# A change to a kernel

A Trainium2 kernel in raw Bass. Each change is traced through the code before it is run; then its result is given, and at the end why.

## The inputs

The reference program's inputs, by name, type and shape:

~~~text
dense_ctx: float32 [512, 16]
ids: int32 [512, 32]
tbl_0: float32 [1250, 32]
tbl_1: float32 [125000, 32]
tbl_2: float32 [125000, 32]
tbl_3: float32 [125000, 32]
tbl_4: float32 [12500, 32]
tbl_5: float32 [12500, 32]
tbl_6: float32 [1250, 32]
tbl_7: float32 [1250, 32]
tbl_8: float32 [125000, 32]
tbl_9: float32 [12500, 32]
tbl_10: float32 [12500, 32]
tbl_11: float32 [125000, 32]
tbl_12: float32 [12500, 32]
tbl_13: float32 [1000, 32]
tbl_14: float32 [125000, 32]
tbl_15: float32 [1000, 32]
tbl_16: float32 [12500, 32]
tbl_17: float32 [125000, 32]
tbl_18: float32 [1000, 32]
tbl_19: float32 [12500, 32]
tbl_20: float32 [1000, 32]
tbl_21: float32 [1000, 32]
tbl_22: float32 [1000, 32]
tbl_23: float32 [1000, 32]
tbl_24: float32 [1250, 32]
tbl_25: float32 [1000, 32]
tbl_26: float32 [1250, 32]
tbl_27: float32 [1000, 32]
tbl_28: float32 [1000, 32]
tbl_29: float32 [1000, 32]
tbl_30: float32 [1250, 32]
tbl_31: float32 [1250, 32]
W_top1: float32 [272, 512]
b_top1: float32 [512]
W_top2: float32 [512, 256]
b_top2: float32 [256]
W_top3: float32 [256, 1]
L0_rec_filter_0: float32 [1, 1024, 128]
L0_rec_filter_1: float32 [1, 4096, 128]
~~~

## The kernel

This version passes the check below.

~~~python
from contextlib import ExitStack
import numpy as np
import concourse.bass as bass
from concourse import mybir
F32 = mybir.dt.float32
F32R = mybir.dt.float32r
I32 = mybir.dt.int32
U32 = mybir.dt.uint32
ALU = mybir.AluOpType
ACT = mybir.ActivationFunctionType
AX = mybir.AxisListType
B, F, D, N, DENSE = 512, 32, 32, 128, 16
TOP1, TOP2 = 512, 256
P = 128
BT = P // D
TILES = B // BT
TG = 4
GROUPS = TILES // TG
COLS = TG * P
KP = 5
SH = P // F
BANK = 512
HB = BANK // N
NK = F // HB
RING = 6
SLOTS = 3
BUFS = 3
LASTK = KP - 1
WHOLE = 2
SPLIT = KP - WHOLE
WARM_UP = 22
W1_LOADS = 4
ACT_BANKS = ((0, 1, 3, 5, 6),) * TG
DVE_BANKS = tuple(tuple(k for k in range(NK) if k not in a) for a in ACT_BANKS)
FOLD = F // 4
HALVES = 2
def signals(banks, g, u, k):
    if k < 0:
        g, u, k = (g, u - 1, k + NK) if u else (g.plus(-1), TG - 1, k + NK)
    return g.times(sum(map(len, banks)), sum(map(len, banks[:u])) + sum(x <= k for x in banks[u]))
class Group:
    def __init__(self, i, r):
        self.i, self.r = (i if 0 <= r < SLOTS else i + r // SLOTS), r % SLOTS
    def plus(self, n):
        return Group(self.i, self.r + n)
    def times(self, k, add=0):
        return self.i * (SLOTS * k) + (self.r * k + add)
    def uses(self, k):
        return self.i * k + k
def wait(engine, semaphore, value):
    if not isinstance(value, int) or value > 0:
        engine.wait_ge(semaphore, value)
def over_groups(engine, body):
    body(Group(0, 0), 0)
    body(Group(0, 1), 1)
    loops = (GROUPS - 2) // SLOTS - 1
    with engine.Fori(0, loops) as i:
        for r in range(2, 2 + SLOTS):
            body(Group(i, r), None)
    for g in range(2 + SLOTS * loops, GROUPS):
        body(Group(g // SLOTS, g % SLOTS), g)
LAST = Group((GROUPS - 1) // SLOTS, (GROUPS - 1) % SLOTS)
def tower(nc, ids, bounds, copy_of, table, dense_t, w0a, w0b, w1, wt1, bt1, wt2, bt2, wt3, y):
    ctx = ExitStack()
    with ctx:
        def sb(name, shape, dt=F32):
            return ctx.enter_context(nc.sbuf_tensor(name, shape, dt))
        def sem(name):
            return ctx.enter_context(nc.semaphore(name))
        et = nc.dram_tensor("et_scratch", [2 * F, B * D], F32, kind="Internal").ap()
        ids_sb = sb("ids_sb", [P, TILES], I32)
        idf = sb("idf", [P, TILES])
        neg = sb("neg", [P, TILES])
        bounds_sb = sb("bounds_sb", [P, 3])
        rows = sb("rows", [P, TILES], U32)
        rows_now = sb("rows_now", [P, SLOTS, TG], U32)
        gat = sb("gat", [P, SLOTS, TG * D])
        es = sb("es", [P, SLOTS, TG, F])
        first = sb("first", [P, COLS])
        second = sb("second", [P, KP, COLS])
        z = sb("z", [P, KP, COLS])
        z_hi = sb("z_hi", [P, KP, COLS], F32R)
        z_lo = sb("z_lo", [P, KP, COLS], F32R)
        copy_sb = sb("copy_sb", [P, 2])
        c = sb("c", [P, COLS])
        c_hi = sb("c_hi", [P, SLOTS, COLS], F32R)
        c_lo = sb("c_lo", [P, SLOTS, COLS], F32R)
        w0_sum = sb("w0_sum", [P, KP, N])
        w0_hi = sb("w0_hi", [P, KP, N], F32R)
        w0_lo = sb("w0_lo", [P, KP, N], F32R)
        w1_hi = sb("w1_hi", [P, F, N], F32R)
        w1_lo = sb("w1_lo", [P, F, N], F32R)
        prod = sb("prod", [P, BUFS, F // 2, N, 2])
        csum = sb("csum", [P, N, 2])
        c1 = sb("c1", [P, 2, N])
        ones_b = sb("ones_b", [P, BT])
        h0 = sb("h0", [P, B])
        hd = sb("hd", [DENSE, B])
        wt1_sb = sb("wt1_sb", [P, 2, TOP1])
        wt1_d = sb("wt1_d", [DENSE, TOP1])
        bt1_sb = sb("bt1_sb", [P, TOP1 // P])
        wt2_sb = sb("wt2_sb", [P, TOP1 // P, TOP2])
        bt2_sb = sb("bt2_sb", [P, TOP2 // P])
        wt3_sb = sb("wt3_sb", [P, TOP2 // P])
        y_sb = sb("y_sb", [1, B])
        w1_raw, w0_raw = (prod[:, b, :, :, :].rearrange("p a n t -> p (a n t)").rearrange("p (h n) -> p h n", n=N)
                          for b in range(2))
        w0a_sb = w0_raw[:, 0:KP, :]
        w0b_sb = w0_raw[:, KP:2 * KP, :]
        a1 = z[:, 0:4, :]
        a1_hi, a1_lo = (x[:, 0:TOP1 // P * HB, :].rearrange("p (k h) n -> p k (h n)", h=HB) for x in (w1_hi, w1_lo))
        a2 = second[:, 0:2, :]
        wt2_hi, wt2_lo = (x[:, 0:2, :].rearrange("p a (k n) -> p (a k) n", n=TOP2) for x in (z_hi, z_lo))
        wt1_hi, wt1_lo = z_hi[:, 2, :], z_lo[:, 2, :]
        h1_hi, h1_lo = z_hi[:, 3, :], z_lo[:, 3, :]
        ps_y = ctx.enter_context(nc.psum_tensor("ps_y", [P, RING, BANK], F32))
        ps_c = ctx.enter_context(nc.psum_tensor("ps_c", [P, COLS], F32))
        ps_h1 = ctx.enter_context(nc.psum_tensor("ps_h1", [P, B], F32))
        ids_in = sem("ids_in")
        w0_in = sem("w0_in")
        w1_in = [sem(f"w1_in{n}") for n in range(W1_LOADS)]
        top_in = sem("top_in")
        rows_step = sem("rows_step")
        w_ready = sem("w_ready")
        w1_hi_ready = sem("w1_hi_ready")
        w0_step = sem("w0_step")
        ones_zeroed = sem("ones_zeroed")
        csum_zeroed = sem("csum_zeroed")
        rows_staged = sem("rows_staged")
        pool_passed = sem("pool_passed")
        sp_passed = sem("sp_passed")
        gathered = [sem(f"gathered{s}") for s in range(SLOTS)]
        et_written = sem("et_written")
        pairs_in = [sem(f"pairs_in{k}") for k in range(KP)]
        es_ready = sem("es_ready")
        z_ready = sem("z_ready")
        z_hi_ready = sem("z_hi_ready")
        z_lo_ready = sem("z_lo_ready")
        l0_done = sem("l0_done")
        c_ready = sem("c_ready")
        c_hi_ready = sem("c_hi_ready")
        c_lo_ready = sem("c_lo_ready")
        first_c_hi = sem("first_c_hi")
        first_c = sem("first_c")
        first_c_lo = sem("first_c_lo")
        h0_done = sem("h0_done")
        y_ready = sem("y_ready")
        act_scaled = sem("act_scaled")
        dve_scaled = sem("dve_scaled")
        folded = sem("folded")
        reduced = sem("reduced")
        c1_ready = sem("c1_ready")
        h1_done = sem("h1_done")
        h1_hi_ready = sem("h1_hi_ready")
        h1_lo_ready = sem("h1_lo_ready")
        top_hi_ready = sem("top_hi_ready")
        top_lo_ready = sem("top_lo_ready")
        a1_hi_ready = sem("a1_hi_ready")
        a1_ready = sem("a1_ready")
        a1_lo_ready = sem("a1_lo_ready")
        mm_top = sem("mm_top")
        act_top = sem("act_top")
        y_out = sem("y_out")
        block = ctx.enter_context(nc.Block())
        def buffer_of(g, u):
            return (TG * g.r + u) % BUFS
        def before(g, u, n=1):
            return (g, u - n) if u >= n else (g.plus(-1), u + TG - n)
        def bank_of(g, u, k):
            return (NK * (TG * g.r + u) + k) % RING
        free = [ps_y[:, bank_of(LAST, TG - 1, k), :] for k in range(NK - RING, NK)]
        ps_a1, ps_a2 = free[:TOP1 // P], free[TOP1 // P:]
        @block.sync
        def _(sp):
            sp.dma_start(ids_sb[:, :], ids).then_inc(ids_in, 16)
            sp.dma_start(bounds_sb[:, :], bounds).then_inc(ids_in, 16)
            sp.dma_start(w0a_sb, w0a).then_inc(w0_in, 16)
            sp.dma_start(w0b_sb, w0b).then_inc(w0_in, 16)
            sp.dma_start(copy_sb[:, :], copy_of).then_inc(w0_in, 16)
            for n in range(W1_LOADS):
                fields = slice(n * F // W1_LOADS, (n + 1) * F // W1_LOADS)
                sp.dma_start(w1_raw[:, fields, :], w1[:, fields, :]).then_inc(w1_in[n], 16)
            def pairs(g):
                cols = g.times(COLS)
                sp.wait_ge(gathered[g.r], g.uses(16 * TG))
                sp.sem_inc(sp_passed, 1)
                for copy in range(2):
                    here = et[copy * F:(copy + 1) * F, bass.ds(cols, COLS)].rearrange("f (b c) -> b f c", b=BT)
                    sp.dma_start(here, gat[:, g.r, :]).then_inc(et_written, 16)
                sp.wait_ge(et_written, g.times(32, 32))
                sp.sem_inc(sp_passed, 1)
                wait(sp, z_ready, g.times(KP))
                sp.sem_inc(sp_passed, 1)
                row = B * D
                lead = et[0:1, bass.ds(cols, COLS)]
                def shifted(rows_on, step):
                    return bass.AP(tensor=lead.tensor, offset=lead.offset + rows_on * row,
                                   ap=[[row, F], [step, SH], [1, COLS]])
                sp.dma_start(first[:, :], shifted(0, 0)).then_inc(pairs_in[0], 16)
                for k in range(KP):
                    sp.dma_start(second[:, k, :], shifted(SH * k, row if k < LASTK else 0)).then_inc(pairs_in[k], 16)
            pairs(Group(0, 0))
            for g in range(1, SLOTS):
                pairs(Group(0, g))
            sp.dma_start(wt1_sb[:, :, :], wt1[0:2 * P, :].rearrange("(k p) n -> p k n", p=P)).then_inc(top_in, 16)
            sp.dma_start(wt1_d[:, :], wt1[2 * P:2 * P + DENSE, :]).then_inc(top_in, 16)
            sp.dma_start(wt2_sb[:, :, :], wt2.rearrange("(k p) n -> p k n", p=P)).then_inc(top_in, 16)
            sp.dma_start(wt3_sb[:, :], wt3).then_inc(top_in, 16)
            sp.dma_start(bt1_sb[:, :], bt1).then_inc(top_in, 16)
            sp.dma_start(bt2_sb[:, :], bt2).then_inc(top_in, 16)
            sp.dma_start(hd[:, :], dense_t).then_inc(top_in, 16)
            def body(g, number):
                if number is None or number + SLOTS < GROUPS:
                    pairs(g.plus(SLOTS))
            over_groups(sp, body)
            sp.wait_ge(act_top, 3)
            sp.dma_start(y, y_sb[:, :]).then_inc(y_out, 16)
            sp.wait_ge(y_out, 16)
        @block.gpsimd
        def _(pool):
            def gather(g, tiles):
                if 0 in tiles:
                    stage(g)
                for u in tiles:
                    pool.indirect_dma_start(
                        out=gat[:, g.r, u * D:(u + 1) * D], out_offset=None, in_=table,
                        in_offset=bass.IndirectOffsetOnAxis(ap=rows_now[:, g.r, u:u + 1], axis=0),
                    ).then_inc(gathered[g.r], 16)
            def stage(g):
                if not isinstance(g.i, int) or g.i > 0:
                    pool.wait_ge(es_ready, g.times(1, 1 - SLOTS))
                    pool.wait_ge(et_written, g.times(32, 32 * (1 - SLOTS)))
                nc.gpsimd.tensor_copy(rows_now[:, g.r, :], rows[:, bass.ds(g.times(TG), TG)]).then_inc(rows_staged, 1)
                pool.wait_ge(rows_staged, g.times(1, 1))
                pool.sem_inc(pool_passed, 1)
            def split_z(g, k):
                pool.wait_ge(z_hi_ready, g.times(SPLIT, k + 1 - WHOLE))
                wait(pool, l0_done, g.times(1))
                nc.gpsimd.tensor_tensor(z_lo[:, k, :], z[:, k, :], z_hi[:, k, :].bitcast(F32),
                                        ALU.subtract).then_inc(z_lo_ready, 1)
            def multiply(g, k):
                pool.wait_ge(pairs_in[k], g.times(32, 32) if k == 0 else g.times(16, 16))
                if k < WHOLE:
                    wait(pool, l0_done, g.times(1))
                else:
                    wait(pool, z_lo_ready, g.times(SPLIT, k + 1 - KP))
                nc.gpsimd.tensor_tensor(z[:, k, :], first[:, :], second[:, k, :], ALU.mult).then_inc(z_ready, 1)
            def fold(g, u):
                last_bank = 2 * FOLD // HB - 1
                pool.wait_ge(act_scaled, signals(ACT_BANKS, g, u, last_bank))
                pool.wait_ge(dve_scaled, signals(DVE_BANKS, g, u, last_bank))
                buf = buffer_of(g, u)
                low, high = prod[:, buf, 0:FOLD // 2, :, :], prod[:, buf, FOLD // 2:FOLD, :, :]
                nc.gpsimd.tensor_tensor(high, high, low, ALU.add).then_inc(folded, 1)
            pool.wait_ge(rows_step, 5)
            for g in range(SLOTS):
                gather(Group(0, g), range(TG))
            Z_AT_FIRST = {0: ((1, 0), (1, 1), (1, 2)), 1: ((1, 3), (1, 4)), 3: ((2, 0),)}
            Z_LO_AT_FIRST = {1: (2,), 2: (3, 4)}
            Z_AT = {0: ((1, 1), (1, 2), (1, 3)), 1: ((1, 4),), 3: ((2, 0),)}
            Z_LO_AT = {1: (2, 3), 2: (4,)}
            def body(g, number):
                more = number is None or number + 1 < GROUPS
                for u in range(TG):
                    products = (Z_AT_FIRST if number == 0 else Z_AT).get(u, ())
                    splits = (Z_LO_AT_FIRST if number == 0 else Z_LO_AT).get(u, ()) if more else ()
                    for n in range(max(len(products), len(splits))):
                        if n < len(products) and (number is None or number + products[n][0] < GROUPS):
                            multiply(g.plus(products[n][0]), products[n][1])
                        if n < len(splits):
                            split_z(g.plus(1), splits[n])
                    if u >= 2 and (number is None or number + SLOTS < GROUPS):
                        gather(g.plus(SLOTS), ((0, 1), (2, 3))[u - 2])
                    fold(g, u)
                    if number == GROUPS - 1 and u >= 2:
                        low, whole, high = ((wt2_lo, wt2_sb[:, :, :], wt2_hi), (wt1_lo, wt1_sb[:, 1, :], wt1_hi))[u - 2]
                        pool.wait_ge(top_hi_ready, u - 1)
                        nc.gpsimd.tensor_tensor(low, whole, high.bitcast(F32), ALU.subtract).then_inc(top_lo_ready, 1)
            over_groups(pool, body)
        @block.scalar
        def _(act):
            def split_z(g, k):
                act.wait_ge(z_ready, g.times(KP, k + 1))
                wait(act, l0_done, g.times(1))
                nc.scalar.activation(z_hi[:, k, :], z[:, k, :], ACT.Copy,
                                     scale=copy_sb[:, 0:1] if k == LASTK else 1.0).then_inc(z_hi_ready, 1)
            def rectify(g, tiles=slice(0, TG), hi_ready=c_hi_ready, ready=c_ready):
                act.wait_ge(l0_done, g.times(1, 1))
                cols = slice(tiles.start * P, tiles.stop * P)
                nc.scalar.activation(c_hi[:, g.r, cols], ps_c[:, cols], ACT.Relu).then_inc(hi_ready, 1)
                wait(act, h0_done, g.times(1))
                nc.scalar.activation(c[:, cols], ps_c[:, cols], ACT.Relu).then_inc(ready, 1)
            def rectify_hi(g):
                act.wait_ge(l0_done, g.times(1, 1))
                nc.scalar.activation(c_hi[:, g.r, :], ps_c[:, :], ACT.Relu).then_inc(c_hi_ready, 1)
            def rectify_whole(g):
                act.wait_ge(c_lo_ready, g.times(1, 1))
                act.wait_ge(h0_done, g.times(1))
                nc.scalar.activation(c[:, :], ps_c[:, :], ACT.Relu).then_inc(c_ready, 1)
            def scale(g, u, k):
                if k == ACT_BANKS[u][0]:
                    if u == 0:
                        act.wait_ge(es_ready, g.times(1, 1))
                    wait(act, reduced, g.times(TG * HALVES, (u + 1 - BUFS) * HALVES))
                act.wait_ge(y_ready, g.times(TG * NK, u * NK + k + 1))
                for j in range(HB):
                    h = HB * k + j
                    last = nc.scalar.activation(prod[:, buffer_of(g, u), h // 2, :, h % 2],
                                                ps_y[:, bank_of(g, u, k), j * N:(j + 1) * N], ACT.Copy,
                                                scale=es[:, g.r, u, h:h + 1])
                last.then_inc(act_scaled, 1)
            for k in range(NK):
                act.wait_ge(w1_in[k * W1_LOADS // NK], 16)
                nc.scalar.activation(w1_hi[:, k * HB:(k + 1) * HB, :], w1_raw[:, k * HB:(k + 1) * HB, :],
                                     ACT.Copy).then_inc(w1_hi_ready, 1)
            for k in range(WHOLE, KP):
                if k == LASTK:
                    act.wait_ge(w0_in, 48)
                split_z(Group(0, 0), k)
            rectify(Group(0, 0), slice(0, 1), first_c_hi, first_c)
            rectify(Group(0, 0), slice(1, TG))
            act.wait_ge(w_ready, 3)
            def body(g, number):
                more = number is None or number + 1 < GROUPS
                for u in range(TG):
                    for k in range(NK):
                        if k in ACT_BANKS[u]:
                            scale(g, u, k)
                        for (n, chunk), at in (Z_HI_AT_FIRST if number == 0 else Z_HI_AT).items():
                            if at == (u, k) and (number is None or number + n < GROUPS):
                                split_z(g.plus(n), chunk)
                        if more and (u, k) == (3, 1):
                            rectify_hi(g.plus(1))
                        if more and (u, k) == (3, 6):
                            rectify_whole(g.plus(1))
            Z_HI_AT_FIRST = {(1, 2): (0, 7), (1, 3): (1, 1), (1, 4): (1, 5)}
            Z_HI_AT = {(1, 2): (0, 4), (1, 3): (0, 6), (1, 4): (1, 5)}
            over_groups(act, body)
            for tiles in (range(TILES - 2), range(TILES - 2, TILES)):
                act.wait_ge(h1_done, tiles.stop)
                cols = slice(BT * tiles.start, BT * tiles.stop)
                nc.scalar.activation(h1_hi[:, cols], ps_h1[:, cols], ACT.Copy).then_inc(h1_hi_ready, 1)
            act.wait_ge(top_in, 7 * 16)
            for j in range(TOP1 // P):
                act.wait_ge(mm_top, j + 1)
                nc.scalar.activation(a1_hi[:, j, :], ps_a1[j], ACT.Relu, bias=bt1_sb[:, j:j + 1]).then_inc(a1_hi_ready, 1)
                nc.scalar.activation(a1[:, j, :], ps_a1[j], ACT.Relu, bias=bt1_sb[:, j:j + 1]).then_inc(a1_ready, 1)
            for j in range(TOP2 // P):
                act.wait_ge(mm_top, 5 + j)
                nc.scalar.activation(a2[:, j, :], ps_a2[j], ACT.Relu, bias=bt2_sb[:, j:j + 1]).then_inc(act_top, 1)
            act.wait_ge(mm_top, 7)
            nc.scalar.activation(y_sb[:, :], ps_c[0:1, :], ACT.Copy).then_inc(act_top, 1)
        @block.vector
        def _(dve):
            dve.wait_ge(ids_in, 32)
            nc.vector.tensor_copy(idf[:, :], ids_sb[:, :]).then_inc(rows_step, 1)
            dve.wait_ge(rows_step, 1)
            nc.vector.tensor_scalar(neg[:, :], idf[:, :], 0.0, bounds_sb[:, 1:2], ALU.is_lt, ALU.mult).then_inc(rows_step, 1)
            dve.wait_ge(rows_step, 2)
            nc.vector.tensor_tensor(idf[:, :], idf[:, :], neg[:, :], ALU.add).then_inc(rows_step, 1)
            dve.wait_ge(rows_step, 3)
            nc.vector.tensor_scalar(neg[:, :], idf[:, :], 0.0, bounds_sb[:, 0:1], ALU.max, ALU.min).then_inc(rows_step, 1)
            dve.wait_ge(rows_step, 4)
            nc.vector.tensor_scalar(rows[:, :], neg[:, :], bounds_sb[:, 2:3], None, ALU.add).then_inc(rows_step, 1)
            nc.vector.memset(csum[:, :, :], 0.0).then_inc(csum_zeroed, 1)
            dve.wait_ge(csum_zeroed, 1)
            nc.vector.memset(ones_b[:, :], 0.0).then_inc(ones_zeroed, 1)
            dve.wait_ge(ones_zeroed, 1)
            for b in range(BT):
                nc.vector.memset(ones_b[b * D:(b + 1) * D, b:b + 1], 1.0).then_inc(ones_zeroed, 1)
            dve.wait_ge(w0_in, 48)
            nc.vector.tensor_tensor(w0_sum[:, :, :], w0a_sb, w0b_sb, ALU.add).then_inc(w0_step, 1)
            dve.wait_ge(w0_step, 1)
            nc.vector.tensor_copy(w0_hi[:, :, :], w0_sum[:, :, :]).then_inc(w0_step, 1)
            dve.wait_ge(w0_step, 2)
            nc.vector.tensor_tensor(w0_lo[:, 0:LASTK, :], w0_sum[:, 0:LASTK, :], w0_hi[:, 0:LASTK, :].bitcast(F32),
                                    ALU.subtract).then_inc(w_ready, 1)
            nc.vector.scalar_tensor_tensor(out=w0_lo[:, LASTK, :], in0=w0_hi[:, LASTK, :].bitcast(F32), scalar=copy_sb[:, 1:2],
                                           in1=w0_sum[:, LASTK, :], op0=ALU.mult, op1=ALU.add).then_inc(w_ready, 1)
            def turn(g):
                dve.wait_ge(gathered[g.r], g.uses(16 * TG))
                nc.vector.transpose(es[:, g.r, :, :].rearrange("p u f -> p (u f)"), gat[:, g.r, :]).then_inc(es_ready, 1)
            def multiply(g, k):
                dve.wait_ge(pairs_in[k], g.times(32, 32) if k == 0 else g.times(16, 16))
                nc.vector.tensor_tensor(z[:, k, :], first[:, :], second[:, k, :], ALU.mult).then_inc(z_ready, 1)
            def split_c(g, tiles=slice(0, TG), ready=c_ready, lo_ready=c_lo_ready):
                dve.wait_ge(ready, g.times(1, 1))
                cols = slice(tiles.start * P, tiles.stop * P)
                nc.vector.tensor_tensor(c_lo[:, g.r, cols], c[:, cols], c_hi[:, g.r, cols].bitcast(F32),
                                        ALU.subtract).then_inc(lo_ready, 1)
            def rest_c(g):
                dve.wait_ge(c_hi_ready, g.times(1, 1))
                nc.vector.scalar_tensor_tensor(out=c_lo[:, g.r, :], in0=ps_c[:, :], scalar=0.0, in1=c_hi[:, g.r, :].bitcast(F32),
                                               op0=ALU.max, op1=ALU.subtract).then_inc(c_lo_ready, 1)
            def sum_h0(g):
                dve.wait_ge(c_ready, g.times(1, 1))
                nc.vector.tensor_reduce(
                    h0[:, bass.ds(g.times(TG * BT), TG * BT)], c[:, :].rearrange("p (t d) -> p t d", d=D),
                    AX.X, ALU.add).then_inc(h0_done, 1)
            def scale(g, u, k):
                if k == DVE_BANKS[u][0]:
                    if u == 0:
                        dve.wait_ge(es_ready, g.times(1, 1))
                    wait(dve, reduced, g.times(TG * HALVES, (u + 1 - BUFS) * HALVES))
                dve.wait_ge(y_ready, g.times(TG * NK, u * NK + k + 1))
                fields = slice(HB * k, HB * (k + 1))
                pairs = slice(HB // 2 * k, HB // 2 * (k + 1))
                nc.vector.tensor_tensor(
                    prod[:, buffer_of(g, u), pairs, :, :],
                    ps_y[:, bank_of(g, u, k), :].rearrange("p (a n t) -> p a n t", n=N, t=2),
                    es[:, g.r, u, fields].rearrange("p (a t) -> p a t", t=2).unsqueeze(2).to_broadcast([P, HB // 2, N, 2]),
                    ALU.mult).then_inc(dve_scaled, 1)
            def reduce(g, u, half):
                if half == 0:
                    dve.wait_ge(folded, g.times(TG, u + 1))
                    dve.wait_ge(act_scaled, signals(ACT_BANKS, g, u, NK - 1))
                    dve.wait_ge(dve_scaled, signals(DVE_BANKS, g, u, NK - 1))
                    wait(dve, c1_ready, g.times(TG, u))
                maps = slice(half * N // HALVES, (half + 1) * N // HALVES)
                nc.vector.tensor_reduce(csum[:, maps, 0], prod[:, buffer_of(g, u), FOLD // 2:F // 2, maps, :].rearrange("p a n t -> p n a t"),
                                        AX.XY, ALU.add).then_inc(reduced, 1)
            def rectify(g, u):
                dve.wait_ge(reduced, g.times(TG * HALVES, (u + 1) * HALVES))
                wait(dve, h1_done, g.times(TG, u - 1))
                nc.vector.tensor_reduce(c1[:, u % 2, :], csum[:, :, :], AX.X, ALU.max).then_inc(c1_ready, 1)
            for k in range(NK):
                dve.wait_ge(w1_hi_ready, k + 1)
                part = slice(k * HB, (k + 1) * HB)
                last = nc.vector.tensor_tensor(w1_lo[:, part, :], w1_raw[:, part, :],
                                               w1_hi[:, part, :].bitcast(F32), ALU.subtract)
            last.then_inc(w_ready, 1)
            turn(Group(0, 0))
            for k in range(KP):
                multiply(Group(0, 0), k)
            for k in range(WHOLE, KP):
                dve.wait_ge(z_hi_ready, k + 1 - WHOLE)
                nc.vector.tensor_tensor(z_lo[:, k, :], z[:, k, :], z_hi[:, k, :].bitcast(F32),
                                        ALU.subtract).then_inc(z_lo_ready, 1)
            split_c(Group(0, 0), slice(0, 1), first_c, first_c_lo)
            split_c(Group(0, 0), slice(1, TG))
            sum_h0(Group(0, 0))
            dve.wait_ge(z_lo_ready, SPLIT)
            dve.wait_ge(w_ready, 3)
            def round_top(out, whole):
                dve.wait_ge(top_in, 7 * 16)
                dve.wait_ge(l0_done, GROUPS)
                nc.vector.tensor_copy(out, whole).then_inc(top_hi_ready, 1)
            def body(g, number):
                more = number is None or number + 1 < GROUPS
                for u in range(TG):
                    for k in range(NK):
                        if k in DVE_BANKS[u]:
                            scale(g, u, k)
                        if k == 2 and not (number == 0 and u < 2):
                            reduce(*before(g, u, 2), 1)
                        if k == 4 and not (number == 0 and u < 2):
                            rectify(*before(g, u, 2))
                        if k == 6 and not (number == 0 and u == 0):
                            reduce(*before(g, u), 0)
                        if number != 0 and (u, k) == (0, 4):
                            sum_h0(g)
                        if number == GROUPS - 1 and (u, k) == (1, 3):
                            round_top(wt2_hi, wt2_sb[:, :, :])
                        if number == GROUPS - 1 and (u, k) == (2, 3):
                            round_top(wt1_hi, wt1_sb[:, 1, :])
                        if more and (u, k) == (2, 3):
                            turn(g.plus(1))
                        if more and (u, k) == (3, 3):
                            rest_c(g.plus(1))
            over_groups(dve, body)
            reduce(LAST, TG - 2, 1)
            rectify(LAST, TG - 2)
            for half in range(HALVES):
                reduce(LAST, TG - 1, half)
            rectify(LAST, TG - 1)
            dve.wait_ge(h1_hi_ready, 2)
            nc.vector.tensor_tensor(h1_lo, ps_h1[:, :], h1_hi.bitcast(F32), ALU.subtract).then_inc(h1_lo_ready, 1)
            for j in range(TOP1 // P):
                dve.wait_ge(a1_ready, j + 1)
                nc.vector.tensor_tensor(a1_lo[:, j, :], a1[:, j, :], a1_hi[:, j, :].bitcast(F32),
                                        ALU.subtract).then_inc(a1_lo_ready, 1)
        @block.tensor
        def _(pe):
            def layer0(g, k):
                if k == 0:
                    wait(pe, c_ready, g.times(1))
                if k < WHOLE:
                    pe.wait_ge(z_ready, g.times(KP, k + 1))
                    nc.tensor.matmul(ps_c[:, :], w0_sum[:, k, :], z[:, k, :].rearrange("p (b u d) -> p u b d", u=TG, b=BT),
                                     start=(k == 0), stop=False)
                    return
                pe.wait_ge(z_lo_ready, g.times(SPLIT, k + 1 - WHOLE))
                high, low = (x[:, k, :].rearrange("p (b u d) -> p u b d", u=TG, b=BT) for x in (z_hi, z_lo))
                if k == LASTK:
                    nc.tensor.matmul(ps_c[:, :], w0_lo[:, k, :], low, start=False, stop=True).then_inc(l0_done, 1)
                    return
                nc.tensor.matmul(ps_c[:, :], w0_hi[:, k, :], high, start=(k == 0), stop=False)
                nc.tensor.matmul(ps_c[:, :], w0_lo[:, k, :], high, start=False, stop=False)
                nc.tensor.matmul(ps_c[:, :], w0_hi[:, k, :], low, start=False, stop=False)
            def layer1(g, u, k, number):
                if number is None or number > 0 or NK * u + k >= RING:
                    wait(pe, act_scaled, signals(ACT_BANKS, g, u, k - RING))
                    wait(pe, dve_scaled, signals(DVE_BANKS, g, u, k - RING))
                out = ps_y[:, bank_of(g, u, k), :]
                hi, lo = (x[:, g.r, u * P:(u + 1) * P] for x in (c_hi, c_lo))
                w_hi, w_lo = (x[:, k * HB:(k + 1) * HB, :].rearrange("p h n -> p (h n)") for x in (w1_hi, w1_lo))
                nc.tensor.matmul(out, hi, w_hi, start=True, stop=False)
                nc.tensor.matmul(out, hi, w_lo, start=False, stop=False)
                if number == 0 and u == 0 and k == 0:
                    pe.wait_ge(first_c_lo, 1)
                elif k == 0 and u == (1 if number == 0 else 0):
                    pe.wait_ge(c_lo_ready, g.times(1, 1))
                nc.tensor.matmul(out, lo, w_hi, start=False, stop=True).then_inc(y_ready, 1)
            def sum_h1(g, u):
                pe.wait_ge(c1_ready, g.times(TG, u + 1))
                nc.tensor.matmul(ps_h1[:, bass.ds(g.times(TG * BT, u * BT), BT)], c1[:, u % 2, :], ones_b[:, :],
                                 start=True, stop=True).then_inc(h1_done, 1)
            pe.wait_ge(ones_zeroed, 1 + BT)
            pe.wait_ge(w_ready, 2)
            pe.wait_ge(es_ready, 1)
            for n in range(WARM_UP):
                nc.tensor.matmul(ps_y[:, 0, :], w0_hi[:, 0, :], w0_hi[:, 0:BANK // N, :].rearrange("p k n -> p (k n)"),
                                 start=True, stop=True)
            for k in range(KP):
                layer0(Group(0, 0), k)
            pe.wait_ge(w_ready, 3)
            Z_USED_AT_FIRST = ((1, 1), (1, 4), (2, 2), (2, 5), (2, 7))
            Z_USED_AT = ((0, 6), (1, 2), (1, 6), (2, 2), (2, 6))
            def body(g, number):
                more = number is None or number + 1 < GROUPS
                z_used_at = Z_USED_AT_FIRST if number == 0 else Z_USED_AT
                for u in range(TG):
                    if number == 0 and u == 0:
                        pe.wait_ge(first_c_hi, 1)
                    elif u == (1 if number == 0 else 0):
                        pe.wait_ge(c_hi_ready, g.times(1, 1))
                    for k in range(NK):
                        layer1(g, u, k, number)
                        if more and (u, k) in z_used_at:
                            layer0(g.plus(1), z_used_at.index((u, k)))
                        if k == 3 and not (number == 0 and u < 3):
                            sum_h1(*before(g, u, 3))
            over_groups(pe, body)
            sum_h1(LAST, TG - 3)
            pe.wait_ge(top_in, 7 * 16)
            pe.wait_ge(h0_done, GROUPS)
            for j in range(TOP1 // P):
                pe.wait_ge(act_scaled, signals(ACT_BANKS, LAST, TG - 1, NK - RING + j))
                pe.wait_ge(dve_scaled, signals(DVE_BANKS, LAST, TG - 1, NK - RING + j))
                cols = slice(j * P, (j + 1) * P)
                nc.tensor.matmul(ps_a1[j], wt1_sb[:, 0, cols], h0[:, :], start=True, stop=False)
                nc.tensor.matmul(ps_a1[j], wt1_d[:, cols], hd[:, :], start=False, stop=False)
            pe.wait_ge(h1_hi_ready, 1)
            sum_h1(LAST, TG - 2)
            sum_h1(LAST, TG - 1)
            pe.wait_ge(top_lo_ready, 2)
            pe.wait_ge(h1_hi_ready, 2)
            for j in range(TOP1 // P):
                nc.tensor.matmul(ps_a1[j], wt1_hi[:, j * P:(j + 1) * P], h1_hi, start=False, stop=False)
                nc.tensor.matmul(ps_a1[j], wt1_lo[:, j * P:(j + 1) * P], h1_hi, start=False, stop=False)
            pe.wait_ge(h1_lo_ready, 1)
            for j in range(TOP1 // P):
                nc.tensor.matmul(ps_a1[j], wt1_hi[:, j * P:(j + 1) * P], h1_lo, start=False, stop=True).then_inc(mm_top, 1)
            for k in range(TOP1 // P):
                pe.wait_ge(a1_hi_ready, k + 1)
                for j in range(TOP2 // P):
                    cols = slice(j * P, (j + 1) * P)
                    nc.tensor.matmul(ps_a2[j], wt2_hi[:, k, cols], a1_hi[:, k, :], start=(k == 0), stop=False)
                    nc.tensor.matmul(ps_a2[j], wt2_lo[:, k, cols], a1_hi[:, k, :], start=False, stop=False)
                pe.wait_ge(a1_lo_ready, k + 1)
                for j in range(TOP2 // P):
                    last = nc.tensor.matmul(ps_a2[j], wt2_hi[:, k, j * P:(j + 1) * P], a1_lo[:, k, :],
                                            start=False, stop=(k == TOP1 // P - 1))
                    if k == TOP1 // P - 1:
                        last.then_inc(mm_top, 1)
            for k in range(TOP2 // P):
                pe.wait_ge(act_top, k + 1)
                last = nc.tensor.matmul(ps_c[0:1, :], wt3_sb[:, k:k + 1], a2[:, k, :],
                                        start=(k == 0), stop=(k == TOP2 // P - 1))
            last.then_inc(mm_top, 1)
def filters_by_bank(w1):
    w = w1.reshape(NK, HB, N, N).transpose(2, 0, 1, 3)
    out = np.empty((N, NK, HB * N), w1.dtype)
    for k in range(NK):
        bank = w[:, k]
        if k in DVE_BANKS[0]:
            bank = bank.reshape(N, HB // 2, 2, N).transpose(0, 1, 3, 2)
        out[:, k] = bank.reshape(N, HB * N)
    return out.reshape(N, F, N)
def pair_rows():
    a = np.full((F, SH, KP), F * F)
    b = np.full((F, SH, KP), F * F)
    for k in range(KP):
        for s in range(SH):
            dist = SH * k + (s if k < LASTK else 0)
            if k == LASTK and s == SH - 1:
                continue
            for h in range(F):
                m = (h + dist) % F
                if dist < F // 2 or (dist == F // 2 and h < F // 2):
                    a[h, s, k] = F * h + m
                    if dist:
                        b[h, s, k] = F * m + h
    return a.reshape(P, KP), b.reshape(P, KP)
def kernel(**inputs):
    import concourse.bacc as bacc
    from concourse.bass_utils import run_bass_kernel_spmd
    x = {name: np.asarray(a) for name, a in inputs.items()}
    tables = [x[f"tbl_{f}"] for f in range(F)]
    counts = np.array([t.shape[0] for t in tables])
    bases = np.cumsum(counts) - counts
    rows_a, rows_b = pair_rows()
    w0 = np.concatenate([x["L0_rec_filter_0"][0], np.zeros((1, N), np.float32)])
    arrays = {
        "ids": np.ascontiguousarray(x["ids"].reshape(TILES, BT, F).transpose(1, 2, 0).reshape(P, TILES)),
        "bounds": np.tile(np.stack([counts - 1, counts, bases], 1).astype(np.float32), (BT, 1)),
        "copy_of": np.tile(np.array([[0, 0], [1, 0], [0, -1], [0, 0]], np.float32), (F, 1)),
        "table": np.concatenate(tables),
        "dense_t": np.ascontiguousarray(x["dense_ctx"].T),
        "w0a": w0[rows_a],
        "w0b": w0[rows_b],
        "w1": filters_by_bank(x["L0_rec_filter_1"][0]),
        "wt1": x["W_top1"],
        "bt1": np.ascontiguousarray(x["b_top1"].reshape(TOP1 // P, P).T),
        "wt2": x["W_top2"],
        "bt2": np.ascontiguousarray(x["b_top2"].reshape(TOP2 // P, P).T),
        "wt3": np.ascontiguousarray(x["W_top3"].reshape(TOP2 // P, P).T),
    }
    nc = bacc.Bacc("TRN2", target_bir_lowering=False, num_devices=1)
    args = [nc.dram_tensor(n, a.shape, mybir.dt.from_np(a.dtype), kind="ExternalInput").ap() for n, a in arrays.items()]
    y = nc.dram_tensor("y", (1, B), F32, kind="ExternalOutput").ap()
    tower(nc, *args, y)
    r = run_bass_kernel_spmd(nc, [arrays], core_ids=[0])
    return r.results[0]["y"].reshape(B, 1)
~~~

## The check

Each version is built for the chip and then run in the instruction-level simulator with its race detector on. The run must end, and the outputs must be finite and agree with the reference within bounds. A version can fail by a data race, a semaphore race, a deadlock, NaN or inf, wrong values, a read of memory that it has not written, or a refusal by the build. The simulator fills memory that was never written with NaN and refuses most reads of bytes that still belong to an earlier tile. The race detector takes semaphore waits and drains, with what follows from them, as order. Queue order serves between TensorE's matmuls and transposes, except in the row-tile case below; on another engine it does not order a compute instruction's write after an earlier compute instruction's read, whatever the distance. It also counts as data races, when nothing orders them, two engines on one PSUM bank and 32-partition quadrant, reads included; two matmuls from different row tiles of one tiling mode into one bank and quadrant; and two Pool instructions in which different Q7 cores both read or both write the same 16 partitions, the cores being counted from each operand's start partition. A wait on an engine's compute instruction covers its earlier compute instructions. Most reads of SBUF or PSUM bytes last written under another tensor's name are refused, padding included.

## Change 1, to the kernel above

~~~diff
--- before.py
+++ after.py
@@ -11,6 +11,9 @@
 AX = mybir.AxisListType
 B, F, D, N, DENSE = 512, 32, 32, 128, 16
 TOP1, TOP2 = 512, 256
+STACK = 64 + DENSE + 1
+TOP_LOADS = 6
+KEEP_WARM = 10
 P = 128
 BT = P // D
 TILES = B // BT
@@ -60,7 +63,7 @@
     for g in range(2 + SLOTS * loops, GROUPS):
         body(Group(g // SLOTS, g % SLOTS), g)
 LAST = Group((GROUPS - 1) // SLOTS, (GROUPS - 1) % SLOTS)
-def tower(nc, ids, bounds, copy_of, table, dense_t, w0a, w0b, w1, wt1, bt1, wt2, bt2, wt3, y):
+def tower(nc, ids, bounds, copy_of, table, dense_x, dense_w, w0a, w0b, w1, wt1, wt2, bt2, wt3, y):
     ctx = ExitStack()
     with ctx:
         def sb(name, shape, dt=F32):
@@ -95,10 +98,16 @@
         c1 = sb("c1", [P, 2, N])
         ones_b = sb("ones_b", [P, BT])
         h0 = sb("h0", [P, B])
-        hd = sb("hd", [DENSE, B])
+        dense_x_sb = sb("dense_x_sb", [STACK, B])
+        dense_w_sb = sb("dense_w_sb", [STACK, TOP1])
+        dense_x_r = sb("dense_x_r", [STACK, B], F32R)
+        dense_w_r = sb("dense_w_r", [STACK, TOP1], F32R)
+        h0_hi = sb("h0_hi", [P, B], F32R)
+        h0_lo = sb("h0_lo", [P, B], F32R)
+        h1 = sb("h1", [P, B])
         wt1_sb = sb("wt1_sb", [P, 2, TOP1])
-        wt1_d = sb("wt1_d", [DENSE, TOP1])
-        bt1_sb = sb("bt1_sb", [P, TOP1 // P])
+        wt1_hi = sb("wt1_hi", [P, 2, TOP1], F32R)
+        wt1_lo = sb("wt1_lo", [P, 2, TOP1], F32R)
         wt2_sb = sb("wt2_sb", [P, TOP1 // P, TOP2])
         bt2_sb = sb("bt2_sb", [P, TOP2 // P])
         wt3_sb = sb("wt3_sb", [P, TOP2 // P])
@@ -107,11 +116,9 @@
                           for b in range(2))
         w0a_sb = w0_raw[:, 0:KP, :]
         w0b_sb = w0_raw[:, KP:2 * KP, :]
-        a1 = z[:, 0:4, :]
         a1_hi, a1_lo = (x[:, 0:TOP1 // P * HB, :].rearrange("p (k h) n -> p k (h n)", h=HB) for x in (w1_hi, w1_lo))
         a2 = second[:, 0:2, :]
         wt2_hi, wt2_lo = (x[:, 0:2, :].rearrange("p a (k n) -> p (a k) n", n=TOP2) for x in (z_hi, z_lo))
-        wt1_hi, wt1_lo = z_hi[:, 2, :], z_lo[:, 2, :]
         h1_hi, h1_lo = z_hi[:, 3, :], z_lo[:, 3, :]
         ps_y = ctx.enter_context(nc.psum_tensor("ps_y", [P, RING, BANK], F32))
         ps_c = ctx.enter_context(nc.psum_tensor("ps_c", [P, COLS], F32))
@@ -152,11 +159,13 @@
         c1_ready = sem("c1_ready")
         h1_done = sem("h1_done")
         h1_hi_ready = sem("h1_hi_ready")
+        h1_ready = sem("h1_ready")
+        stacked_rest = sem("stacked_rest")
         h1_lo_ready = sem("h1_lo_ready")
+        last_h1_lo = sem("last_h1_lo")
         top_hi_ready = sem("top_hi_ready")
         top_lo_ready = sem("top_lo_ready")
         a1_hi_ready = sem("a1_hi_ready")
-        a1_ready = sem("a1_ready")
         a1_lo_ready = sem("a1_lo_ready")
         mm_top = sem("mm_top")
         act_top = sem("act_top")
@@ -170,6 +179,7 @@
             return (NK * (TG * g.r + u) + k) % RING
         free = [ps_y[:, bank_of(LAST, TG - 1, k), :] for k in range(NK - RING, NK)]
         ps_a1, ps_a2 = free[:TOP1 // P], free[TOP1 // P:]
+        early, late = slice(0, BT * (TILES - 2)), slice(BT * (TILES - 2), B)
         @block.sync
         def _(sp):
             sp.dma_start(ids_sb[:, :], ids).then_inc(ids_in, 16)
@@ -203,12 +213,11 @@
             for g in range(1, SLOTS):
                 pairs(Group(0, g))
             sp.dma_start(wt1_sb[:, :, :], wt1[0:2 * P, :].rearrange("(k p) n -> p k n", p=P)).then_inc(top_in, 16)
-            sp.dma_start(wt1_d[:, :], wt1[2 * P:2 * P + DENSE, :]).then_inc(top_in, 16)
+            sp.dma_start(dense_w_sb[:, :], dense_w).then_inc(top_in, 16)
             sp.dma_start(wt2_sb[:, :, :], wt2.rearrange("(k p) n -> p k n", p=P)).then_inc(top_in, 16)
             sp.dma_start(wt3_sb[:, :], wt3).then_inc(top_in, 16)
-            sp.dma_start(bt1_sb[:, :], bt1).then_inc(top_in, 16)
             sp.dma_start(bt2_sb[:, :], bt2).then_inc(top_in, 16)
-            sp.dma_start(hd[:, :], dense_t).then_inc(top_in, 16)
+            sp.dma_start(dense_x_sb[:, :], dense_x).then_inc(top_in, 16)
             def body(g, number):
                 if number is None or number + SLOTS < GROUPS:
                     pairs(g.plus(SLOTS))
@@ -272,11 +281,18 @@
                     if u >= 2 and (number is None or number + SLOTS < GROUPS):
                         gather(g.plus(SLOTS), ((0, 1), (2, 3))[u - 2])
                     fold(g, u)
-                    if number == GROUPS - 1 and u >= 2:
-                        low, whole, high = ((wt2_lo, wt2_sb[:, :, :], wt2_hi), (wt1_lo, wt1_sb[:, 1, :], wt1_hi))[u - 2]
-                        pool.wait_ge(top_hi_ready, u - 1)
-                        nc.gpsimd.tensor_tensor(low, whole, high.bitcast(F32), ALU.subtract).then_inc(top_lo_ready, 1)
+                    if number == GROUPS - 1:
+                        for n in ((0,), (1,), (2,), ())[u]:
+                            low, whole, high = remainders[n]
+                            pool.wait_ge(top_hi_ready, (1, 2, 5)[n])
+                            nc.gpsimd.tensor_tensor(low, whole, high.bitcast(F32), ALU.subtract).then_inc(top_lo_ready, 1)
+            remainders = ((wt2_lo, wt2_sb[:, :, :], wt2_hi), (wt1_lo[:, :, :], wt1_sb[:, :, :], wt1_hi[:, :, :]),
+                          (h0_lo[:, :], h0[:, :], h0_hi[:, :]))
             over_groups(pool, body)
+            pool.wait_ge(h1_ready, 1)
+            pool.wait_ge(h1_hi_ready, 1)
+            nc.gpsimd.tensor_tensor(h1_lo[:, early], h1[:, early], h1_hi[:, early].bitcast(F32),
+                                    ALU.subtract).then_inc(h1_lo_ready, 1)
         @block.scalar
         def _(act):
             def split_z(g, k):
@@ -297,6 +313,8 @@
                 act.wait_ge(c_lo_ready, g.times(1, 1))
                 act.wait_ge(h0_done, g.times(1))
                 nc.scalar.activation(c[:, :], ps_c[:, :], ACT.Relu).then_inc(c_ready, 1)
+            def round_top(out, whole):
+                nc.scalar.activation(out, whole, ACT.Copy).then_inc(top_hi_ready, 1)
             def scale(g, u, k):
                 if k == ACT_BANKS[u][0]:
                     if u == 0:
@@ -329,6 +347,19 @@
                         for (n, chunk), at in (Z_HI_AT_FIRST if number == 0 else Z_HI_AT).items():
                             if at == (u, k) and (number is None or number + n < GROUPS):
                                 split_z(g.plus(n), chunk)
+                        if number == GROUPS - 1 and (u, k) == (0, 4):
+                            act.wait_ge(top_in, TOP_LOADS * 16)
+                            act.wait_ge(l0_done, GROUPS)
+                            round_top(wt2_hi, wt2_sb[:, :, :])
+                        if number == GROUPS - 1 and (u, k) == (1, 1):
+                            round_top(wt1_hi[:, :, :], wt1_sb[:, :, :])
+                        if number == GROUPS - 1 and (u, k) == (1, 5):
+                            round_top(dense_x_r[:, :], dense_x_sb[:, :])
+                        if number == GROUPS - 1 and (u, k) == (2, 1):
+                            round_top(dense_w_r[:, :], dense_w_sb[:, :])
+                        if number == GROUPS - 1 and (u, k) == (2, 4):
+                            act.wait_ge(h0_done, GROUPS)
+                            round_top(h0_hi[:, :], h0[:, :])
                         if more and (u, k) == (3, 1):
                             rectify_hi(g.plus(1))
                         if more and (u, k) == (3, 6):
@@ -336,15 +367,14 @@
             Z_HI_AT_FIRST = {(1, 2): (0, 7), (1, 3): (1, 1), (1, 4): (1, 5)}
             Z_HI_AT = {(1, 2): (0, 4), (1, 3): (0, 6), (1, 4): (1, 5)}
             over_groups(act, body)
-            for tiles in (range(TILES - 2), range(TILES - 2, TILES)):
-                act.wait_ge(h1_done, tiles.stop)
-                cols = slice(BT * tiles.start, BT * tiles.stop)
-                nc.scalar.activation(h1_hi[:, cols], ps_h1[:, cols], ACT.Copy).then_inc(h1_hi_ready, 1)
-            act.wait_ge(top_in, 7 * 16)
+            act.wait_ge(h1_done, TILES - 2)
+            nc.scalar.activation(h1_hi[:, early], ps_h1[:, early], ACT.Copy).then_inc(h1_hi_ready, 1)
+            nc.scalar.activation(h1[:, early], ps_h1[:, early], ACT.Copy).then_inc(h1_ready, 1)
+            act.wait_ge(h1_done, TILES)
+            nc.scalar.activation(h1_hi[:, late], ps_h1[:, late], ACT.Copy).then_inc(h1_hi_ready, 1)
             for j in range(TOP1 // P):
                 act.wait_ge(mm_top, j + 1)
-                nc.scalar.activation(a1_hi[:, j, :], ps_a1[j], ACT.Relu, bias=bt1_sb[:, j:j + 1]).then_inc(a1_hi_ready, 1)
-                nc.scalar.activation(a1[:, j, :], ps_a1[j], ACT.Relu, bias=bt1_sb[:, j:j + 1]).then_inc(a1_ready, 1)
+                nc.scalar.activation(a1_hi[:, j, :], ps_a1[j], ACT.Relu).then_inc(a1_hi_ready, 1)
             for j in range(TOP2 // P):
                 act.wait_ge(mm_top, 5 + j)
                 nc.scalar.activation(a2[:, j, :], ps_a2[j], ACT.Relu, bias=bt2_sb[:, j:j + 1]).then_inc(act_top, 1)
@@ -441,10 +471,6 @@
             sum_h0(Group(0, 0))
             dve.wait_ge(z_lo_ready, SPLIT)
             dve.wait_ge(w_ready, 3)
-            def round_top(out, whole):
-                dve.wait_ge(top_in, 7 * 16)
-                dve.wait_ge(l0_done, GROUPS)
-                nc.vector.tensor_copy(out, whole).then_inc(top_hi_ready, 1)
             def body(g, number):
                 more = number is None or number + 1 < GROUPS
                 for u in range(TG):
@@ -459,10 +485,6 @@
                             reduce(*before(g, u), 0)
                         if number != 0 and (u, k) == (0, 4):
                             sum_h0(g)
-                        if number == GROUPS - 1 and (u, k) == (1, 3):
-                            round_top(wt2_hi, wt2_sb[:, :, :])
-                        if number == GROUPS - 1 and (u, k) == (2, 3):
-                            round_top(wt1_hi, wt1_sb[:, 1, :])
                         if more and (u, k) == (2, 3):
                             turn(g.plus(1))
                         if more and (u, k) == (3, 3):
@@ -474,11 +496,12 @@
                 reduce(LAST, TG - 1, half)
             rectify(LAST, TG - 1)
             dve.wait_ge(h1_hi_ready, 2)
-            nc.vector.tensor_tensor(h1_lo, ps_h1[:, :], h1_hi.bitcast(F32), ALU.subtract).then_inc(h1_lo_ready, 1)
+            nc.vector.tensor_tensor(h1_lo[:, late], ps_h1[:, late], h1_hi[:, late].bitcast(F32),
+                                    ALU.subtract).then_inc(last_h1_lo, 1)
             for j in range(TOP1 // P):
-                dve.wait_ge(a1_ready, j + 1)
-                nc.vector.tensor_tensor(a1_lo[:, j, :], a1[:, j, :], a1_hi[:, j, :].bitcast(F32),
-                                        ALU.subtract).then_inc(a1_lo_ready, 1)
+                dve.wait_ge(a1_hi_ready, j + 1)
+                nc.vector.scalar_tensor_tensor(out=a1_lo[:, j, :], in0=ps_a1[j], scalar=0.0, in1=a1_hi[:, j, :].bitcast(F32),
+                                               op0=ALU.max, op1=ALU.subtract).then_inc(a1_lo_ready, 1)
         @block.tensor
         def _(pe):
             def layer0(g, k):
@@ -542,25 +565,39 @@
                             sum_h1(*before(g, u, 3))
             over_groups(pe, body)
             sum_h1(LAST, TG - 3)
-            pe.wait_ge(top_in, 7 * 16)
-            pe.wait_ge(h0_done, GROUPS)
+            pe.wait_ge(top_lo_ready, 3)
+            pe.wait_ge(stacked_rest, 2)
             for j in range(TOP1 // P):
                 pe.wait_ge(act_scaled, signals(ACT_BANKS, LAST, TG - 1, NK - RING + j))
                 pe.wait_ge(dve_scaled, signals(DVE_BANKS, LAST, TG - 1, NK - RING + j))
                 cols = slice(j * P, (j + 1) * P)
-                nc.tensor.matmul(ps_a1[j], wt1_sb[:, 0, cols], h0[:, :], start=True, stop=False)
-                nc.tensor.matmul(ps_a1[j], wt1_d[:, cols], hd[:, :], start=False, stop=False)
+                nc.tensor.matmul(ps_a1[j], dense_w_r[:, cols], dense_x_r[:, :], start=True, stop=False)
+                nc.tensor.matmul(ps_a1[j], wt1_hi[:, 0, cols], h0_hi[:, :], start=False, stop=False)
+                nc.tensor.matmul(ps_a1[j], wt1_lo[:, 0, cols], h0_hi[:, :], start=False, stop=False)
+                nc.tensor.matmul(ps_a1[j], wt1_hi[:, 0, cols], h0_lo[:, :], start=False, stop=False)
+            def add_h1(j, columns, weights, values, stop):
+                return nc.tensor.matmul(ps_a1[j][:, columns], weights[:, 1, j * P:(j + 1) * P], values[:, columns],
+                                        start=False, stop=stop)
             pe.wait_ge(h1_hi_ready, 1)
+            for j in range(TOP1 // P):
+                add_h1(j, early, wt1_hi, h1_hi, False)
+                add_h1(j, early, wt1_lo, h1_hi, False)
+            pe.wait_ge(h1_lo_ready, 1)
+            for j in range(TOP1 // P):
+                add_h1(j, early, wt1_hi, h1_lo, False)
+            pe.wait_ge(act_scaled, signals(ACT_BANKS, LAST, TG - 1, 6))
+            for n in range(KEEP_WARM):
+                nc.tensor.matmul(ps_a2[0], wt1_hi[:, 0, 0:P], wt1_hi[:, 1, :], start=True, stop=True)
             sum_h1(LAST, TG - 2)
             sum_h1(LAST, TG - 1)
-            pe.wait_ge(top_lo_ready, 2)
+            pe.wait_ge(dve_scaled, signals(DVE_BANKS, LAST, TG - 1, NK - 1))
             pe.wait_ge(h1_hi_ready, 2)
             for j in range(TOP1 // P):
-                nc.tensor.matmul(ps_a1[j], wt1_hi[:, j * P:(j + 1) * P], h1_hi, start=False, stop=False)
-                nc.tensor.matmul(ps_a1[j], wt1_lo[:, j * P:(j + 1) * P], h1_hi, start=False, stop=False)
-            pe.wait_ge(h1_lo_ready, 1)
+                add_h1(j, late, wt1_hi, h1_hi, False)
+                add_h1(j, late, wt1_lo, h1_hi, False)
+            pe.wait_ge(last_h1_lo, 1)
             for j in range(TOP1 // P):
-                nc.tensor.matmul(ps_a1[j], wt1_hi[:, j * P:(j + 1) * P], h1_lo, start=False, stop=True).then_inc(mm_top, 1)
+                add_h1(j, late, wt1_hi, h1_lo, True).then_inc(mm_top, 1)
             for k in range(TOP1 // P):
                 pe.wait_ge(a1_hi_ready, k + 1)
                 for j in range(TOP2 // P):
@@ -602,6 +639,13 @@
                     if dist:
                         b[h, s, k] = F * m + h
     return a.reshape(P, KP), b.reshape(P, KP)
+def stacked(rows, last):
+    out = np.zeros((STACK, rows.shape[1]), np.float32)
+    for at in (0, 32, 64):
+        out[at:at + DENSE] = rows
+    for at in (0, 64):
+        out[at + DENSE] = last
+    return out
 def kernel(**inputs):
     import concourse.bacc as bacc
     from concourse.bass_utils import run_bass_kernel_spmd
@@ -616,12 +660,12 @@
         "bounds": np.tile(np.stack([counts - 1, counts, bases], 1).astype(np.float32), (BT, 1)),
         "copy_of": np.tile(np.array([[0, 0], [1, 0], [0, -1], [0, 0]], np.float32), (F, 1)),
         "table": np.concatenate(tables),
-        "dense_t": np.ascontiguousarray(x["dense_ctx"].T),
+        "dense_x": stacked(x["dense_ctx"].T, np.ones((1, B), np.float32)),
+        "dense_w": stacked(x["W_top1"][2 * P:], x["b_top1"][None, :]),
         "w0a": w0[rows_a],
         "w0b": w0[rows_b],
         "w1": filters_by_bank(x["L0_rec_filter_1"][0]),
         "wt1": x["W_top1"],
-        "bt1": np.ascontiguousarray(x["b_top1"].reshape(TOP1 // P, P).T),
         "wt2": x["W_top2"],
         "bt2": np.ascontiguousarray(x["b_top2"].reshape(TOP2 // P, P).T),
         "wt3": np.ascontiguousarray(x["W_top3"].reshape(TOP2 // P, P).T),
~~~

### Trace

1. The hunks, in order.
 - Constants: `STACK` = 64+16+1 = 81, `TOP_LOADS` = 6, `KEEP_WARM` = 10.
 - `tower` signature: `dense_x`, `dense_w` replace `dense_t`; `bt1` goes.
 - SBUF: `hd`, `wt1_d`, `bt1_sb` go. New: `dense_x_sb`, `dense_w_sb`, `dense_x_r`, `dense_w_r`, `h0_hi`, `h0_lo`, `h1`, and own tensors `wt1_hi`, `wt1_lo` [128, 2, 512]. The `a1` view goes.
 - Semaphores: `h1_ready`, `stacked_rest`, `last_h1_lo` are new; `a1_ready` goes.
 - `early` = columns 0..503, `late` = 504..511.
 - SP: six top loads on `top_in`.
 - Pool: three remainders in the last group on `top_lo_ready`, then `h1_lo[:, early]`.
 - ACT: `round_top` five times on `top_hi_ready`; early `h1_hi` and `h1`; late `h1_hi`; no bias for `a1_hi`.
 - DVE: `round_top` and its two calls go; late `h1_lo` on `last_h1_lo`; `a1_lo` from PSUM.
 - PE: the head of the top tower is rewritten, with waits on `top_lo_ready` 3 and `stacked_rest` 2.
 - Host: `stacked`, new inputs.

2. SBUF space. Tensors of the kernel before the change, in bytes per partition: index tensors about 2108, `gat`+`es` 3072, `first` 2048, four 10240-byte tensors 40960, `copy_sb` 8, `c` 2048, `c_hi`+`c_lo` 12288, the three w0 tensors 7680, `w1_hi`+`w1_lo` 32768, `prod` 49152, `csum`+`c1` 2048, and the rest about 18.4 KB, near 170.6 KB (decimal) in all. The change adds 4×2048 + 3×2048 + 2×4096 = 22528 and removes about 4112. The total is near 189000 bytes, against roughly 212992 usable (the Trainium skill's SBUF page gives about 208 KiB). It fits.

3. Loads. Are there six increments on `top_in`? `wt1_sb`, `dense_w_sb`, `wt2_sb`, `wt3_sb`, `bt2_sb`, `dense_x_sb`: six times 16 is 96, which is `TOP_LOADS * 16`. ACT waits for the full 96, so all six have landed. The host arrays are [81, 512] each and match the tiles; `stacked` zeroes the gaps, so all 81 rows are written.

4. ACT roundings in the last group (number 31). At (0, 4) it waits `top_in` 96 and `l0_done` 32, then writes `wt2_hi`, which is `z_hi[:, 0:2, :]`. Layer 0 is complete at 32, so no reader of `z_hi` remains. Then `wt1_hi` at (1, 1), `dense_x_r` at (1, 5), `dense_w_r` at (2, 1), and `h0_hi` at (2, 4) after `h0_done` 32. `sum_h0` runs once before the loop and 31 times in it, so 32 is reached at DVE's (0, 4). All five calls increment only `top_hi_ready`, ending at 5.

5. Pool remainders. After fold 0 it waits `top_hi_ready` 1, after fold 1 it waits 2, after fold 2 it waits 5. Can this form a cycle with ACT? ACT's u=2 scales wait `reduced` 31·8 + 0 = 248, all earlier groups' tiles, whose folds precede. Fold 2 waits only banks 0..3, of which ACT scales 0, 1 and 3 before (2, 4) and DVE scales bank 2. ACT reaches (2, 4) without needing fold 3, so the count of 5 arrives. `top_lo_ready` ends at 3. `wt2_lo` lies in `z_lo[:, 0:2, :]`, which nothing else uses; `h0_lo` reads `h0` ordered through ACT's `h0_done` wait. These accesses close.

6. PE head of the top tower: `pe.wait_ge(top_lo_ready, 3)` is satisfied by step 5. Next is `pe.wait_ge(stacked_rest, 2)`. Who increments `stacked_rest`?
 - SP's loads increment `top_in` only.
 - Pool's new instructions increment `top_lo_ready` and `h1_lo_ready`.
 - ACT's `round_top` increments `top_hi_ready`; its tail increments `h1_hi_ready`, `h1_ready`, `a1_hi_ready`, `act_top`.
 - DVE's hunks increment `last_h1_lo` and `a1_lo_ready`; the hunk that removes `round_top` puts nothing in its place.
 - PE increments `h1_done` and `mm_top` in this stretch.
 The name was born in this change (`stacked_rest = sem("stacked_rest")`), so unchanged code cannot increment it. It appears at its declaration and in this one wait. It stays at 0, and 2 is never met.

7. Is something else consistent with a missing producer? `stacked` places the dense rows at partitions 0, 32 and 64, with the last row under the first and third. That layout suits a high part, another high part and a remainder. Yet `dense_x_r` and `dense_w_r` are filled only by plain ACT copies of all 81 rows, so no remainder is written anywhere. The two absent increments match two absent remainder writes. Were the wait passed, the product would also add the dense term up to three times and the bias twice; the wait precedes that.

8. What each engine then does. `sum_h1(LAST, TG - 3)` stands before the wait, so `h1_done` reaches 126 = `TILES - 2`. ACT passes its wait of 126, writes early `h1_hi` and `h1`; Pool waits `h1_ready` 1 and `h1_hi_ready` 1, writes early `h1_lo` and ends its section. ACT then waits `h1_done` 128, which needs the two `sum_h1` calls behind PE's blocked wait. DVE's last `rectify` waits `h1_done` 31·4 + 2 = 126 and passes; DVE then waits `h1_hi_ready` 2, behind ACT. SP waits `act_top` 3. PE, ACT, DVE and SP are stuck, and no DMA in flight will raise a semaphore.

9. Could an earlier fault be met? Pool operands are all SBUF, as required by the Trainium skill's PSUM page, which bars GpSimd from PSUM. ACT's two reads of `ps_h1[:, early]` follow `h1_done` 126, and the later PE writes to that bank sit behind `h1_lo_ready` 1, itself behind `h1_ready`; even reached, they would be ordered. DVE's `a1_lo` reads one PSUM operand after `a1_hi_ready`, which follows ACT's read of that bank. Each new f32r operand is a tensor of that dtype filled by ACT, Pool or DVE. `add_h1` on `late` has 8 columns, and on `early` 504, within one bank. No race, stale read or illegal operand shows before the blocked wait.

10. Weighing. The unsatisfied `stacked_rest` wait is certain on every schedule and comes before any top-tower matmul. The repeated dense term would give wrong values only behind it. The forecast is a hang on PE, with ACT, DVE and SP waiting behind it.

Verdict before the run: it deadlocks (chance of passing: 2 in 100).

### Result

The version deadlocked.

~~~text
DeadlockException: Deadlock detected!
simulate(): machine quiescent with 18 timeline(s) still parked — deadlock:
  core 0 I-2019: parked on SemWait { wait: SyncWait { sync_type: semaphore, id: 143, ant_name: Some("h1_done"), wait_mode: sem_ge_imm, wait_value: Some(128), wait_reg: None }, receive_overhead_ns: 8 }
  core 0 I-2907: parked on SemWait { wait: SyncWait { sync_type: semaphore, id: 144, ant_name: Some("h1_hi_ready"), wait_mode: sem_ge_imm, wait_value: Some(2), wait_reg: None }, receive_overhead_ns: 7 }
  core 0 I-290: parked on SemWait { wait: SyncWait { sync_type: semaphore, id: 154, ant_name: Some("act_top"), wait_mode: sem_ge_imm, wait_value: Some(3), wait_reg: None }, receive_overhead_ns: 0 }
[cut]
~~~

## Trying a fix

Step 6 found it: `stacked_rest` has no producer, so PE never meets 2. The printed waits are those behind it: ACT's `h1_done` 128, DVE's `h1_hi_ready` 2, SP's `act_top` 3; the message is cut before PE's. DVE must supply step 7's two missing remainders.

~~~diff
--- before.py
+++ after.py
@@ -488,4 +488,10 @@
                         if more and (u, k) == (2, 3):
                             turn(g.plus(1))
+                        if number == GROUPS - 1 and (u, k) == (3, 3):
+                            dve.wait_ge(top_hi_ready, 4)
+                            for out, whole, rest in ((dense_x_r, dense_x_sb, slice(32, 32 + DENSE)),
+                                                     (dense_w_r, dense_w_sb, slice(64, STACK))):
+                                nc.vector.tensor_tensor(out[rest, :], whole[rest, :], out[rest, :].bitcast(F32),
+                                                        ALU.subtract).then_inc(stacked_rest, 1)
                         if more and (u, k) == (3, 3):
                             rest_c(g.plus(1))
~~~

Two DVE increments meet the wait of 2. Rows 32 to 47 hold the remainder of x and rows 64 to 80 that of the weights and bias, so the stacked product is high·high, low·high and high·low, with the bias once. ACT reaches count 4 at (2, 1), needing nothing from DVE's (3, 3), so no cycle arises. Both inputs share a start quadrant. The in-place f32r write and the top tower, never yet run, remain the risk. Chance of passing: 88 in 100.

The patched version passed the check.

The pass confirms that a producer reaching 2 ends the hang and that the completed product agrees within the bounds; it was not run on a chip. The patch cures the fault. "DVE must supply" is too strong: the printed code needs two remainder writes and names no engine for them. The x remainder needs count 3 only but waits for 4 and (3, 3), which is more order than it needs.

## Why change 1 failed

The rule comes from the code: a wait for 2 on a counter that no instruction increments cannot end. Before the change PE waited there on `top_in` and `h0_done`, both with producers, and its dense product read the loaded fp32 tensors `wt1_d` and `hd`, so no remainder was needed. A chip would hang too; the Trainium skill's page on hangs lists unsatisfiable semaphore waits as a cause (not run).

The trace in hindsight. Step 6 decided it, by listing each engine's increments and finding no producer; step 8's chain matches the three printed parked waits. Step 2 is false in "the rest about 18.4 KB": the remaining tensors take 16432 bytes, which is what the total of 170612 needs. The final sum, 189028, stands. Step 7's second fault, three dense terms and two biases, follows from the code behind the wait; the patched version lacks it, since its two subtractions turn one block on each side into a remainder. Its pass also bears out the guess that two remainder writes were missing. No step rested on left-out lines.

To carry over. When a change adds a semaphore and a wait on it, list every increment of that name and check that the sum reaches the waited value; a missing producer may also mean missing writes of the data it would announce.
